# Decoder layer with attention, state-space scan and routed experts

A Trainium2 kernel in raw Bass, and a series of changes to it. Each change is traced through the code, then its result is given.

The kernel runs as a chain of blocks: `project` makes the projections, convolution and scan inputs, `mix` runs attention and the scan, `close` applies the output projection, norms and shared expert, and `route` and `tiles` send tokens through 16 experts in 47 slot tiles of 128 rows. Each block gives every engine its own instruction stream. A `Track` is one semaphore per engine role to which each named instruction adds 1, in a fixed order of names per trip, and waits compute the count for a trip and a name; credits let the first trips pass. In `mix`, 64 steps are pipelined three deep (main, lag, last) with most buffers in pairs, and the attention output of even and odd steps uses the two halves of the first 256 columns of the one PSUM tensor `ob`. DMA loads have semaphores of their own, counted in sixteens.

## The inputs

The reference program's inputs, by name, type and shape:

~~~text
x: float32 [4, 512, 512]
ctx_1024: float32 [4, 512, 256]
L0_attn_Wq: float32 [512, 512]
L0_attn_bq: float32 [512]
L0_attn_Wk: float32 [512, 64]
L0_attn_bk: float32 [64]
L0_attn_Wv: float32 [512, 64]
L0_attn_bv: float32 [64]
L0_attn_Wo: float32 [512, 512]
L0_attn_bo: float32 [512]
L0_xattn_in_proj_w: float32 [512, 256]
L0_xattn_conv_w: float32 [512, 1, 4]
L0_xattn_conv_b: float32 [512]
L0_xattn_x_proj_w: float32 [48, 512]
L0_xattn_dt_proj_w: float32 [512, 16]
L0_xattn_dt_proj_b: float32 [512]
L0_xattn_A_log: float32 [512, 16]
L0_xattn_D: float32 [512]
L0_ffn_router_weight: float32 [16, 512]
L0_ffn_e_bias: float32 [16]
L0_ffn_w_up: float32 [16, 512, 256]
L0_ffn_w_down: float32 [16, 256, 512]
L0_ffn_shared_up: float32 [512, 1024]
L0_ffn_shared_down: float32 [1024, 512]
~~~

## The kernel

This version passes the check below. Parts that the changes do not touch are left out, as marked.

~~~python
import concourse.bass as bass
from concourse import mybir
from contextlib import ExitStack
F32 = mybir.dt.float32
BF16 = mybir.dt.bfloat16
I32 = mybir.dt.int32
U32 = mybir.dt.uint32
ALU = mybir.AluOpType
ACT = mybir.ActivationFunctionType
AX = mybir.AxisListType
P = 128
B, T, D = 4, 512, 512
DC = 256
H, KV, DH = 16, 2, 32
N, R, TAPS = 16, 16, 4
NT = T // P
KD = D // P
KC = DC // P
STEPS = B * H
HPK = H // KV
E, FE, FS = 16, 256, 1024
GR = 4
EPS = 1e-5
MASKED = -1e30
BIG = 1e30
SLOT_TILES = (B * T * 2 + E * (P - 1)) // P
SLOTS = SLOT_TILES * P
def settle(eng, sem):
    eng.sem_inc(sem, 1)
class Track:
    def __init__(self, nc, ctx, name, names, credit=0):
        self.sem = ctx.enter_context(nc.semaphore(name))
        self.index = {n: k for k, n in enumerate(names)}
        self.n, self.credit, self.next = len(names), credit, 0
    def start(self, eng):
        if self.credit:
            eng.sem_inc(self.sem, self.credit * self.n)
    def done(self, instruction, name):
        assert self.index[name] == self.next % self.n, (name, self.next % self.n)
        self.next += 1
        instruction.then_inc(self.sem, 1)
    def wait(self, eng, it, name):
        eng.wait_ge(self.sem, (it + self.credit) * self.n + self.index[name] + 1)
def project(nc, d, keep):
    ctx = ExitStack()
    with ctx:
        def sb(name, shape, dt=F32):
            return ctx.enter_context(nc.sbuf_tensor(name, shape, dt))
# ... lines 49 to 69 left out
        mean_var = sb("mean_var", [P, NT, 2])
        rstd = sb("rstd", [P, NT])
        q_stage = sb("q_stage", [P, KD, T])
        ctx_t = sb("ctx_t", [P, KC, T])
        xp = sb("xp", [P, KD, TAPS - 1 + T])
        xc = work(2)
        u = work(3)
        ex = sb("ex", [P, KD, T])
        ln = sb("ln", [P, KD, T])
        k_stage = ln[0:KV * DH, 0, :]
        dt_low = ex[0:R, 0, :]
        w1 = xp[:, :, TAPS - 1:]
        du_skip = x_n_t
        bank = [ctx.enter_context(nc.psum_tensor(f"pa{i}", [P, 512], F32)) for i in range(8)]
        s_w = ctx.enter_context(nc.semaphore("a_weights"))
        s_const = ctx.enter_context(nc.semaphore("a_const"))
        s_settle = ctx.enter_context(nc.semaphore("a_settle"))
        s_x = ctx.enter_context(nc.semaphore("a_x"))
        s_c = ctx.enter_context(nc.semaphore("a_ctx"))
        s_q = ctx.enter_context(nc.semaphore("a_q"))
        s_k = ctx.enter_context(nc.semaphore("a_k"))
        four = range(4)
        pe_t = Track(nc, ctx, "a_pe", [f"in{j}" for j in four] + [f"xT{k}" for k in four] + [f"q{m}" for m in four]
                     + ["k", "v", "low", "bc"] + [f"dt{j}" for j in four] + [f"du{l}" for l in four]
                     + [f"Du{l}" for l in four], 1)
        act_t = Track(nc, ctx, "a_act", [f"xp{j}" for j in four] + ["sd"] + [f"xT{k}" for k in four]
                      + ["silu", "low", "B", "C", "abs", "exp", "ln"] + [f"du{l}" for l in four] + [f"Du{l}" for l in four], 1)
        dve_t = Track(nc, ctx, "a_dve", [f"st{t}" for t in four] + [f"ag{t}" for t in four]
                      + [f"c{k}{j}" for k in range(TAPS) for j in four] + ["rstd"] + [f"xn{t}" for t in four]
                      + [f"q{m}" for m in four] + ["k", "v"] + [f"Du{j}" for j in four] + [f"dt{j}" for j in four]
                      + ["w1", "rest", "sum", "dt"], 1)
        pool_t = Track(nc, ctx, "a_pool", ["du"], 1)
        a_log_ready = ctx.enter_context(nc.semaphore("a_alog"))
        block = ctx.enter_context(nc.Block())
        WEIGHTS = 14
        @block.sync
        def _(sp):
            def load_batch(b):
                pe_t.wait(sp, b - 1, "xT3")
                sp.dma_start(xt[:, :, :], d["x"][b, :, :].rearrange("(t p) c -> p t c", p=P)).then_inc(s_x, 16)
                pe_t.wait(sp, b - 1, "in3")
                sp.dma_start(ctx_t[:, :, :], d["ctx_t"][b, :, :].rearrange("(k p) t -> p k t", p=P)).then_inc(s_c, 16)
            def w(out, in_):
                sp.dma_start(out, in_).then_inc(s_w, 16)
            w(w_in[:, :, :], d["w_in"].rearrange("(k p) n -> p k n", p=P))
            w(conv_w[:, :, :], d["conv_w"].rearrange("(k p) o n -> p k (o n)", p=P))
            w(wq[:, :, :], d["wq"].rearrange("(k p) n -> p k n", p=P))
            w(wk[:, :, :], d["wk"].rearrange("(k p) n -> p k n", p=P))
            w(wv[:, :, :], d["wv"].rearrange("(k p) n -> p k n", p=P))
            w(w_x[:, :, :], d["w_x"].rearrange("(k p) n -> p k n", p=P))
            w(w_dt[:, :], d["w_dt"])
            w(bk[:, :], d["bk"].rearrange("(n a) -> n a", a=1))
            w(bv[:, :], d["bv"].rearrange("(a n) -> a n", a=1).broadcast_to([P, KV * DH]))
            w(a_log[:, :, :], d["a_log"].rearrange("(k p) n -> p k n", p=P))
            for out, name in ((bq, "bq"), (conv_b, "conv_b"), (dt_b, "dt_b"), (skip_d, "skip_d")):
                w(out[:, :], d[name].rearrange("(p k) -> p k", p=P))
            with sp.Fori(0, B) as b:
                load_batch(b)
                dve_t.wait(sp, b, "q3")
                sp.dma_start(d["q_t"][b, :, :, :].rearrange("m p t -> p m t"), q_stage[:, :, :]).then_inc(s_q, 16)
                dve_t.wait(sp, b, "k")
                for kv in range(KV):
                    sp.dma_start(keep["k_t"][:, b * KV + kv, :], ln[kv * DH:(kv + 1) * DH, 0, :]).then_inc(s_k, 16)
            sp.wait_ge(s_q, 16 * B)
            sp.wait_ge(s_k, 32 * B)
        @block.gpsimd
        def _(pool):
            pool.memset(ident[:, :], 0.0).then_inc(s_const, 1)
            pool.wait_ge(s_const, 1)
            pool.affine_select(out=ident[:, :], in_=ident[:, :], compare_op=ALU.not_equal, fill=1.0, base=0,
                               pattern=[[-1, P]], channel_multiplier=1).then_inc(s_const, 1)
            pool.memset(keep["mask"][:, :], 0.0).then_inc(s_const, 1)
            pool.wait_ge(s_const, 3)
            pool.affine_select(out=keep["mask"][:, :], in_=keep["mask"][:, :], compare_op=ALU.is_ge, fill=MASKED,
                               base=0, pattern=[[-1, P]], channel_multiplier=1).then_inc(s_const, 1)
            pool.memset(xp[:, :, 0:TAPS - 1], 0.0).then_inc(s_const, 1)
            pool.memset(eps[:, :], EPS).then_inc(s_const, 1)
            pool.wait_ge(s_const, 6)
            pool.tensor_copy(keep["ident_bf"][:, :], ident[:, :]).then_inc(s_const, 1)
            pool_t.start(pool)
            with pool.Fori(0, B) as b:
                dve_t.wait(pool, b, "dt")
                act_t.wait(pool, b, "silu")
                pool.tensor_tensor(ex[:, :, :].rearrange("p a t -> p (a t)"),
                                   keep["dt"][:, b, :], u[:, :, :].rearrange("p a t -> p (a t)"), ALU.mult)\
                    .then_inc(pool_t.sem, 1)
        @block.tensor
        def _(pe):
            pe_t.start(pe)
            pe.wait_ge(s_w, 16 * WEIGHTS)
            pe.wait_ge(s_const, 7)
            def group(out, pairs):
                for n, (l, r) in enumerate(pairs):
                    last = pe.matmul(out, l, r, start=(n == 0), stop=(n == len(pairs) - 1))
                return last
            with pe.Fori(0, B) as b:
                pe.wait_ge(s_c, b * 16 + 16)
                for j in four:
                    if j == 0:
                        act_t.wait(pe, b - 1, "C")
                    if j == 2:
                        dve_t.wait(pe, b - 1, "dt3")
                    pe_t.done(group(bank[j][:, :], [(w_in[:, k, j * P:(j + 1) * P], ctx_t[:, k, :]) for k in range(KC)]), f"in{j}")
                for k in four:
                    if k == 0:
                        dve_t.wait(pe, b, "xn3")
# ... lines 176 to 199 left out
                for j in four:
                    if j >= 2:
                        dve_t.wait(pe, b, f"dt{j - 2}")
                    pe_t.done(pe.matmul(bank[2 + j % 2][:, :], w_dt[:, j * P:(j + 1) * P], dt_low, start=True, stop=True), f"dt{j}")
                pe.wait_ge(pool_t.sem, b + 2)
                for l in four:
                    if l == 0:
# ... lines 207 to 209 left out
                    else:
                        act_t.wait(pe, b, f"du{l - 2}")
                    for j in four:
                        last = pe.transpose(bank[4 + l % 2][:, j * P:(j + 1) * P], ex[:, j, l * P:(l + 1) * P], ident[:, :])
                    pe_t.done(last, f"du{l}")
                for l in four:
                    if l < 2:
                        dve_t.wait(pe, b, f"q{l + 2}")
                    else:
                        act_t.wait(pe, b, f"Du{l - 2}")
                    for j in four:
                        last = pe.transpose(bank[6 + l % 2][:, j * P:(j + 1) * P], du_skip[:, j, l * P:(l + 1) * P], ident[:, :])
                    pe_t.done(last, f"Du{l}")
        @block.scalar
        def _(act):
            act_t.start(act)
            act.wait_ge(s_w, 16 * WEIGHTS)
            act.wait_ge(s_const, 6)
            act.activation(a_log[:, :, :], a_log[:, :, :], ACT.Exp).then_inc(a_log_ready, 1)
            with act.Fori(0, B) as b:
                for j in four:
                    pe_t.wait(act, b, f"in{j}")
                    if j == 0:
                        dve_t.wait(act, b - 1, "rest")
                    act_t.done(act.activation(xp[:, j, TAPS - 1:], bank[j][:, :], ACT.Copy), f"xp{j}")
                dve_t.wait(act, b, "ag3")
                act_t.done(act.activation(rstd[:, :], mean_var[:, :, 1], ACT.Sqrt, bias=eps[:, 0:1]), "sd")
                for k in four:
                    pe_t.wait(act, b, f"xT{k}")
                    if k == 0:
                        pe_t.wait(act, b - 1, "Du3")
                    act_t.done(act.activation(x_n_t[:, k, :], bank[4 + k % 2][:, :], ACT.Copy), f"xT{k}")
                dve_t.wait(act, b, "c33")
                dve_t.wait(act, b - 1, "Du3")
                act.wait_ge(pool_t.sem, b + 1)
                act_t.done(act.activation(u[:, :, :], xc[:, :, :], ACT.Silu), "silu")
                pe_t.wait(act, b, "low")
# ... lines 247 to 251 left out
                dve_t.wait(act, b, "dt3")
                act_t.done(act.activation(ex[:, :, :], xc[:, :, :], ACT.Abs), "abs")
                act_t.wait(act, b, "abs")
                act_t.done(act.activation(ex[:, :, :], ex[:, :, :], ACT.Exp, scale=-1.0), "exp")
                act_t.wait(act, b, "exp")
                act.wait_ge(s_k, b * 32 + 32)
                act_t.done(act.activation(ln[:, :, :], ex[:, :, :], ACT.Ln, bias=1.0), "ln")
                for l in four:
                    pe_t.wait(act, b, f"du{l}")
                    act_t.done(act.activation(keep["du_t"][:, b, l * D:(l + 1) * D], bank[4 + l % 2][:, :], ACT.Copy), f"du{l}")
                for l in four:
                    pe_t.wait(act, b, f"Du{l}")
                    act_t.done(act.activation(keep["acc"][:, b, l * D:(l + 1) * D], bank[6 + l % 2][:, :], ACT.Copy), f"Du{l}")
        @block.vector
        def _(dve):
            dve_t.start(dve)
            dve.wait_ge(s_w, 16 * WEIGHTS)
            dve.wait_ge(s_const, 7)
            dve.wait_ge(a_log_ready, 1)
            for b in range(B):
                dve.tensor_scalar(keep["a_flat"][:, b * N * KD:(b + 1) * N * KD].rearrange("p (n k) -> p k n", k=KD),
                                  a_log[:, :, :], -1.0, None, ALU.mult).then_inc(a_log_ready, 1)
            with dve.Fori(0, B) as b:
                dve.wait_ge(s_x, b * 16 + 16)
                for t in four:
                    dve_t.done(dve.bn_stats(stats[:, t, :], xt[:, t, :]), f"st{t}")
                for t in four:
                    dve_t.wait(dve, b, f"st{t}")
                    settle(dve, s_settle)
                    dve_t.done(dve.bn_aggr(mean_var[:, t, :], stats[:, t, :]), f"ag{t}")
                for k in range(TAPS):
                    for j in four:
                        tap = TAPS - 1 - k
                        if k == 0:
                            act_t.wait(dve, b, f"xp{j}")
                            if j == 0:
                                pool_t.wait(dve, b - 1, "du")
                            ins = dve.tensor_scalar(xc[:, j, :], xp[:, j, tap:tap + T], conv_w[:, j, tap:tap + 1],
                                                    conv_b[:, j:j + 1], ALU.mult, ALU.add)
                        else:
                            dve_t.wait(dve, b, f"c{k - 1}{j}")
                            ins = dve.scalar_tensor_tensor(xc[:, j, :], xp[:, j, tap:tap + T], conv_w[:, j, tap:tap + 1],
                                                           xc[:, j, :], ALU.mult, ALU.add)
                        dve_t.done(ins, f"c{k}{j}")
                act_t.wait(dve, b, "sd")
# ... lines 297 to 301 left out
                for m in four:
                    pe_t.wait(dve, b, f"q{m}")
                    if m == 0:
                        dve.wait_ge(s_q, b * 16)
                    dve_t.done(dve.tensor_scalar(q_stage[:, m, :], bank[6 + m % 2][:, :], bq[:, m:m + 1], DH ** -0.5,
                                                 ALU.add, ALU.mult), f"q{m}")
# ... lines 308 to 330 left out
def mix(nc, d, keep):
    ctx = ExitStack()
    with ctx:
        def sb(name, shape, dt=F32):
            return ctx.enter_context(nc.sbuf_tensor(name, shape, dt))
        ident, ident_bf, mask = keep["ident"], keep["ident_bf"], keep["mask"]
        q_t = [sb(f"q_t{s}", [DH, T]) for s in range(2)]
        dbu_t = [sb(f"dbu_t{s}", [P, NT, D]) for s in range(2)]
        da = [sb(f"da{s}", [P, T]) for s in range(2)]
        state = [sb(f"state{s}", [P, KD, T]) for s in range(2)]
        PW = P * NT * (NT + 1) // 2
        prob = [sb(f"prob{s}", [P, PW]) for s in range(2)]
        prob_t = [sb(f"prob_t{s}", [P, T]) for s in range(2)]
        neg_max = [sb(f"neg_max{s}", [P, NT]) for s in range(2)]
        row_sum = [sb(f"row_sum{s}", [P, NT]) for s in range(3)]
        rinv = sb("rinv", [P, NT])
        zero = sb("zero", [P, 1, P])
        s_zero = ctx.enter_context(nc.semaphore("b_zero"))
        s_fill = ctx.enter_context(nc.semaphore("b_fill"))
        def pb(name):
            return ctx.enter_context(nc.psum_tensor(name, [P, 512], F32))
        sc = [pb(f"sc{i}") for i in range(2)]
        xb = [pb(f"xb{i}") for i in range(2)]
        yb = [pb(f"yb{i}") for i in range(2)]
        tb = pb("tb")
        ob = pb("ob")
        four = range(4)
        off = [P * j * (j + 1) // 2 for j in four]
        s_q = [ctx.enter_context(nc.semaphore(f"b_q{s}")) for s in range(2)]
        s_settle = ctx.enter_context(nc.semaphore("b_settle"))
        pe_m = Track(nc, ctx, "b_pe_main", [f"{w}{j}" for j in four for w in ("qk", "x")], 2)
        pe_l = Track(nc, ctx, "b_pe_lag", [f"{w}{j}" for j in four for w in ("pt", "y", "pv")], 2)
        act_m = Track(nc, ctx, "b_act_main", [f"{w}{j}" for j in four for w in ("a", "p")], 2)
        act_l = Track(nc, ctx, "b_act_lag", [f"pt{j}" for j in four], 2)
        dve_m = Track(nc, ctx, "b_dve_main", [f"{w}{j}" for j in four for w in ("max", "scan")], 2)
        dve_l = Track(nc, ctx, "b_dve_lag", [f"acc{j}" for j in four], 2)
        dve_2 = Track(nc, ctx, "b_dve_last", ["rinv", "out"], 2)
        pool_m = Track(nc, ctx, "b_pool", [f"m{l}" for l in four], 2)
        def run(eng, step, tail=True):
            step(0, 0, (True, False, False))
            step(1, 1, (True, True, False))
            with eng.Fori(2, STEPS - 1, 2) as i:
                step(i, 0, (True, True, True))
                step(i + 1, 1, (True, True, True))
            step(STEPS, 0, (False, True, True))
            step(STEPS + 1, 1, (False, False, True))
        block = ctx.enter_context(nc.Block())
        @block.sync
        def _(sp):
            def load(i, s):
                pe_m.wait(sp, i - 2, "qk3")
                sp.dma_start(q_t[s][:, :], d["q_rows"][i, :, :]).then_inc(s_q[s], 16)
            with sp.Fori(0, STEPS - 1, 2) as i:
                load(i, 0)
                load(i + 1, 1)
            sp.wait_ge(s_zero, 1)
            with sp.Fori(0, SLOT_TILES + 1) as n:
                sp.dma_start(d["sorted_tiles"][n, :, :].rearrange("p (a c) -> p a c", c=P),
                             zero[:, :, :].broadcast_to([P, D // P, P])).then_inc(s_fill, 16)
            sp.wait_ge(s_fill, 16 * (SLOT_TILES + 1))
        @block.gpsimd
        def _(pool):
            pool_m.start(pool)
            pool.memset(zero[:, :, :], 0.0).then_inc(s_zero, 1)
            def weigh(i, s):
                pe_m.wait(pool, i - 2, "x3")
                for l in four:
                    pool_m.done(pool.tensor_tensor(
                        dbu_t[s][:, l, :], keep["du_t"][:, i // N, l * D:(l + 1) * D],
                        keep["b_flat"][:, bass.ds(i * NT + l, 1)].broadcast_to([P, D]), ALU.mult), f"m{l}")
            with pool.Fori(0, STEPS - 1, 2) as i:
                weigh(i, 0)
                weigh(i + 1, 1)
        @block.tensor
        def _(pe):
            pe_m.start(pe)
            pe_l.start(pe)
            def step(i, s, parts):
                main, lag, _ = parts
                s1 = 1 - s
                for j in four:
                    if main:
                        if j == 0:
                            pe.wait_ge(s_q[s], i // 2 * 16 + 16)
                        act_m.wait(pe, i if j >= 2 else i - 1, f"p{(j - 2) % 4}")
                        n = (j + 1) * P
                        settle(pe, s_settle)
                        pe.matmul(sc[j % 2][:, 0:n], q_t[s][:, j * P:(j + 1) * P], keep["k_t"][:, i // HPK, 0:n],
                                  start=True, stop=False)
                        pe_m.done(pe.matmul(sc[j % 2][:, n - P:n], ident_bf[:, :], mask[:, :], start=False, stop=True), f"qk{j}")
                    if lag:
                        act_m.wait(pe, i - 1, f"p{j}")
                        act_l.wait(pe, i - 1 if j else i - 2, f"pt{(j - 1) % 4}")
                        for t in range(j + 1):
                            last = pe.transpose(tb[:, t * P:(t + 1) * P], prob[s1][:, off[j] + t * P:off[j] + (t + 1) * P], ident[:, :])
                        pe_l.done(last, f"pt{j}")
                    if main:
                        if j == 0:
                            pool_m.wait(pe, i, "m3")
                        dve_m.wait(pe, i if j >= 2 else i - 1, f"scan{(j - 2) % 4}")
                        for l in four:
                            last = pe.transpose(xb[j % 2][:, l * P:(l + 1) * P], dbu_t[s][:, l, j * P:(j + 1) * P], ident[:, :])
                        pe_m.done(last, f"x{j}")
                    if lag:
                        if j == 0:
                            dve_m.wait(pe, i - 1, "scan3")
                        dve_l.wait(pe, i - 1 if j >= 2 else i - 2, f"acc{(j - 2) % 4}")
                        for k in four:
                            last = pe.transpose(yb[j % 2][:, k * P:(k + 1) * P], state[s1][:, k, j * P:(j + 1) * P], ident[:, :])
                        pe_l.done(last, f"y{j}")
                        act_l.wait(pe, i - 1, f"pt{j}")
                        if j == 0:
                            dve_2.wait(pe, i - 2, "out")
                        for t in range(j + 1):
                            last = pe.matmul(ob[:, s1 * P + j * DH:s1 * P + (j + 1) * DH], prob_t[j % 2][:, t * P:(t + 1) * P],
                                             keep["v"][:, (i - 1) // HPK, t * DH:(t + 1) * DH], start=(t == 0), stop=(t == j))
                        pe_l.done(last, f"pv{j}")
            run(pe, step)
        @block.scalar
        def _(act):
            act_m.start(act)
            act_l.start(act)
            def step(i, s, parts):
                main, lag, _ = parts
                for j in four:
                    if main:
                        dve_m.wait(act, i if j >= 2 else i - 1, f"scan{(j - 2) % 4}")
                        act_m.done(act.activation(da[j % 2][:, :], keep["dt"][:, i // N, j * T:(j + 1) * T], ACT.Exp,
                                                  scale=keep["a_flat"][:, bass.ds(i * KD + j, 1)]), f"a{j}")
# ... lines 460 to 470 left out
        def _(dve):
            dve_m.start(dve)
            dve_l.start(dve)
            dve_2.start(dve)
            def step(i, s, parts):
                main, lag, last = parts
                if last:
                    pe_l.wait(dve, i - 2, "pv3")
                    dve_2.done(dve.reciprocal(rinv[:, :], row_sum[s][:, :]), "rinv")
                    dve_2.wait(dve, i - 2, "rinv")
                    dve_2.done(dve.tensor_tensor(
                        keep["attn"][:, (i - 2) // H, :].rearrange("p (t h c) -> p t h c", t=NT, h=H)[:, :, (i - 2) % H, :],
                        ob[:, s * P:(s + 1) * P].rearrange("p (t c) -> p t c", t=NT),
# ... lines 484 to 500 left out
def close(nc, d, keep):
    ctx = ExitStack()
    with ctx:
        def sb(name, shape, dt=F32):
            return ctx.enter_context(nc.sbuf_tensor(name, shape, dt))
        ident = keep["ident"]
        FK = FS // P
# ... lines 508 to 522 left out
        bank = [ctx.enter_context(nc.psum_tensor(f"pc{i}", [P, 512], F32)) for i in range(8)]
        four, eight = range(4), range(FK)
        s_w = ctx.enter_context(nc.semaphore("c_weights"))
        s_eps = ctx.enter_context(nc.semaphore("c_eps"))
        s_settle_dve = ctx.enter_context(nc.semaphore("c_settle_dve"))
        s_settle_pool = ctx.enter_context(nc.semaphore("c_settle_pool"))
        s_x = ctx.enter_context(nc.semaphore("c_x"))
# ... lines 530 to 541 left out
        def _(sp):
            def w(out, in_):
                sp.dma_start(out, in_).then_inc(s_w, 16)
            w(wo[:, :, :], d["wo"].rearrange("(k p) n -> p k n", p=P))
            w(bo[:, :], d["bo"].rearrange("(a n) -> a n", a=1).broadcast_to([P, D]))
            w(w_r[:, :, :], d["w_r"].rearrange("(k p) n -> p k n", p=P))
            w(s_up[:, :, :], d["s_up"].rearrange("(k p) n -> p k n", p=P))
            w(s_down[:, :, :], d["s_down"].rearrange("(k p) n -> p k n", p=P))
            with sp.Fori(0, B) as b:
                dve_t.wait(sp, b - 1, "base3")
                sp.dma_start(x1[:, :, :], d["x"][b, :, :].rearrange("(t p) c -> p t c", p=P)).then_inc(s_x, 16)
        @block.gpsimd
        def _(pool):
            pool_t.start(pool)
            pool.memset(eps[:, :], EPS).then_inc(s_eps, 1)
            pool.wait_ge(s_w, 5 * 16)
            pool.wait_ge(s_eps, 1)
            with pool.Fori(0, B) as b:
                pe_t.wait(pool, b - 1, "down3")
                settle(pool, s_settle_pool)
                pool_t.done(pool.tensor_copy(attn_b.rearrange("p t c -> p (t c)"), keep["attn"][:, b, :]), "attn")
                pool.wait_ge(s_x, b * 16 + 16)
                pool_t.done(pool.tensor_tensor(x1[:, :, :], x1[:, :, :],
                                               bo[:, :].rearrange("p (a c) -> p a c", a=1).broadcast_to([P, NT, D]), ALU.add), "xbo")
                dve_t.wait(pool, b, "n3")
                settle(pool, s_settle_pool)
                pool_t.done(pool.tensor_copy(keep["attn"][:, b, :], z[:, :, :].rearrange("p t c -> p (t c)")), "keep")
                for m in eight:
                    act_t.wait(pool, b, f"relu{m}")
                    pool_t.done(pool.tensor_tensor(h_t[:, m, :], relu[m % 2][:, :], relu[m % 2][:, :], ALU.mult), f"sq{m}")
        @block.tensor
        def _(pe):
            pe_t.start(pe)
            pe.wait_ge(s_w, 5 * 16)
            def group(out, pairs):
                for n, (l, r) in enumerate(pairs):
                    last = pe.matmul(out, l, r, start=(n == 0), stop=(n == len(pairs) - 1))
                return last
            with pe.Fori(0, B) as b:
                pool_t.wait(pe, b, "attn")
                for k in four:
                    act_t.wait(pe, b if k >= 2 else b - 1, f"{'aT' if k >= 2 else 'nT'}{(k - 2) % 4}")
# ... lines 584 to 621 left out
        def _(act):
            act_t.start(act)
            act.wait_ge(s_eps, 1)
            with act.Fori(0, B) as b:
                pe_t.wait(act, b - 1, f"up{FK - 1}")
                for k in four:
                    pe_t.wait(act, b, f"aT{k}")
                    act_t.done(act.activation(tr[:, k, :], bank[k % 2][:, :], ACT.Copy), f"aT{k}")
                dve_t.wait(act, b, "ag13")
                act_t.done(act.activation(rstd[:, :], mean_var[:, :, 1], ACT.Sqrt, bias=eps[:, 0:1]), "sd1")
                dve_t.wait(act, b, "z3")
                act_t.done(act.activation(z[:, :, :], z[:, :, :], ACT.Silu), "silu")
                dve_t.wait(act, b, "ag23")
                act_t.done(act.activation(rstd[:, :], mean_var[:, :, 1], ACT.Sqrt, bias=eps[:, 0:1]), "sd2")
                for k in four:
                    pe_t.wait(act, b, f"nT{k}")
                    act_t.done(act.activation(tr[:, k, :], bank[k % 2][:, :], ACT.Copy), f"nT{k}")
                for m in eight:
                    pe_t.wait(act, b, f"up{m}")
                    pool_t.wait(act, b if m >= 2 else b - 1, f"sq{(m - 2) % FK}")
                    act_t.done(act.activation(relu[m % 2][:, :], bank[6 + m % 2][:, :], ACT.Relu), f"relu{m}")
        @block.vector
        def _(dve):
            dve_t.start(dve)
            dve.wait_ge(s_eps, 1)
            def norm(b, n, src, names):
                for t in four:
                    dve_t.wait(dve, b, src(t))
                    if t == 0 and n == 1:
                        pass
                    dve_t.done(dve.bn_stats(stats[:, t, :], x1[:, t, :]), f"st{n}{t}")
                for t in four:
                    dve_t.wait(dve, b, f"st{n}{t}")
                    settle(dve, s_settle_dve)
                    dve_t.done(dve.bn_aggr(mean_var[:, t, :], stats[:, t, :]), f"ag{n}{t}")
                act_t.wait(dve, b, f"sd{n}")
                dve_t.done(dve.reciprocal(rstd[:, :], rstd[:, :]), f"rstd{n}")
                dve_t.wait(dve, b, f"rstd{n}")
                if n == 1:
                    pool_t.wait(dve, b - 1, "keep")
                    pe_t.wait(dve, b - 1, "nT3")
                else:
                    pe_t.wait(dve, b, "zT3")
                for t in four:
                    dve_t.done(dve.tensor_scalar(z[:, t, :], x1[:, t, :], mean_var[:, t, 0:1], rstd[:, t:t + 1],
                                                 ALU.subtract, ALU.mult), names(t))
            with dve.Fori(0, B) as b:
                pool_t.wait(dve, b, "xbo")
                for t in four:
                    pe_t.wait(dve, b, f"wo{t}")
# ... lines 672 to 686 left out
def experts(nc, d, keep):
    ctx = ExitStack()
    with ctx:
        def sb(name, shape, dt=F32):
            return ctx.enter_context(nc.sbuf_tensor(name, shape, dt))
        ident = keep["ident"]
        TT = B * NT
        GS = E // GR
        FK = FE // P
# ... lines 696 to 716 left out
        s_w = ctx.enter_context(nc.semaphore("d_weights"))
        s_b = ctx.enter_context(nc.semaphore("d_bias"))
        s_done = ctx.enter_context(nc.semaphore("d_routed"))
        s_sc = ctx.enter_context(nc.semaphore("d_scatter"))
        with ExitStack() as inner:
            route(nc, d, keep, inner, dict(w_up=w_up, w_down=w_down, prob=prob, hot=hot, weight=weight, slot_i=slot_i,
                                           expert_i=expert_i, bias=bias, s_w=s_w, s_b=s_b, s_done=s_done, s_sc=s_sc))
        with ExitStack() as inner:
            tiles(nc, d, keep, inner, dict(w_up=w_up, w_down=w_down, weight=weight, slot_i=slot_i, expert_i=expert_i))
def route(nc, d, keep, ctx, r):
    TT, GS = B * NT, E // GR
    def sb(name, shape, dt=F32):
        return ctx.enter_context(nc.sbuf_tensor(name, shape, dt))
# ... lines 730 to 749 left out
    psum = [ctx.enter_context(nc.psum_tensor(f"pr{i}", [P, TT * E], F32)) for i in range(2)]
    s_c = ctx.enter_context(nc.semaphore("d_const"))
    s_ch = ctx.enter_context(nc.semaphore("d_chain"))
    s_e = ctx.enter_context(nc.semaphore("d_exp"))
    s_cnt = ctx.enter_context(nc.semaphore("d_count"))
    s_pre = ctx.enter_context(nc.semaphore("d_prefix"))
    block = ctx.enter_context(nc.Block())
    @block.sync
    def _(sp):
        sp.dma_start(r["bias"][:, :], d["e_bias"].rearrange("(a n) -> a n", a=1).broadcast_to([P, E])).then_inc(r["s_b"], 16)
        for e in range(E):
            sp.dma_start(r["w_up"][:, e, :].rearrange("p (k n) -> p k n", k=KD),
                         d["w_up"][e, :, :].rearrange("(k p) n -> p k n", p=P)).then_inc(r["s_w"], 16)
            sp.dma_start(r["w_down"][:, e, :].rearrange("p (k n) -> p k n", k=FE // P),
                         d["w_down"][e, :, :].rearrange("(k p) n -> p k n", p=P)).then_inc(r["s_w"], 16)
        sp.wait_ge(r["s_w"], 16 * 2 * E)
        sp.wait_ge(r["s_b"], 16)
    @block.scalar
    def _(act):
        act.activation(prob, keep["logits"][:, :, :].rearrange("p b (t e) -> p (b t) e", t=NT), ACT.Exp, scale=-1.0).then_inc(s_e, 1)
    @block.gpsimd
    def _(pool):
        pool.memset(before_bf[:, :], 1.0).then_inc(s_c, 1)
        pool.wait_ge(s_c, 1)
        pool.affine_select(out=before_bf[:, :], in_=before_bf[:, :], compare_op=ALU.is_ge, fill=0.0, base=-1,
                           pattern=[[1, P]], channel_multiplier=-1).then_inc(s_c, 1)
        pool.memset(ones_bf[:, :], 1.0).then_inc(s_c, 1)
        pool.memset(ones[:, :], 1.0).then_inc(s_c, 1)
        pool.memset(base[:, 0, :], 0.0).then_inc(s_c, 1)
        pool.iota(falling[:, :], [[-1, E]], base=E, channel_multiplier=0, allow_small_or_imprecise_dtypes=True).then_inc(s_c, 1)
        pool.iota(row_start[:, :], [[P, E]], base=0, channel_multiplier=0, allow_small_or_imprecise_dtypes=True).then_inc(s_c, 1)
        pool.iota(tile_id[:, :], [[1, SLOT_TILES]], base=0, channel_multiplier=0, allow_small_or_imprecise_dtypes=True).then_inc(s_c, 1)
        pool.wait_ge(r["s_done"], 1)
        for k in range(2):
            for t in range(TT):
                pool.indirect_dma_start(out=d["sorted_x"], out_offset=bass.IndirectOffsetOnAxis(ap=r["slot_i"][:, k, t:t + 1], axis=0),
                                        in_=keep["attn"][:, t // NT, (t % NT) * D:(t % NT + 1) * D], in_offset=None)\
                    .then_inc(r["s_sc"], 16)
        pool.wait_ge(r["s_sc"], 16 * 2 * TT)
    @block.tensor
    def _(pe):
        pe.wait_ge(s_c, 8)
        pe.wait_ge(s_cnt, 1)
        pe.matmul(psum[0][:, :], before_bf[:, :], count_bf[:, :], start=True, stop=True).then_inc(s_pre, 1)
        pe.matmul(psum[1][:, :], ones_bf[:, :], count_bf[:, :], start=True, stop=True).then_inc(s_pre, 1)
# ... lines 795 to 876 left out
def tiles(nc, d, keep, ctx, r):
    def sb(name, shape, dt=F32):
        return ctx.enter_context(nc.sbuf_tensor(name, shape, dt))
    ident = keep["ident"]
    FK = FE // P
    TT = B * NT
# ... lines 883 to 888 left out
    bank = [ctx.enter_context(nc.psum_tensor(f"pe{i}", [P, 512], F32)) for i in range(8)]
    s_x = [ctx.enter_context(nc.semaphore(f"e_x{s}")) for s in range(2)]
    s_y = [ctx.enter_context(nc.semaphore(f"e_y{s}")) for s in range(2)]
    s_g = [ctx.enter_context(nc.semaphore(f"e_g{s}")) for s in range(2)]
    s_o = ctx.enter_context(nc.semaphore("e_out"))
# ... lines 894 to 901 left out
    LAST = SLOT_TILES - 1
    assert LAST % 2 == 0
    block = ctx.enter_context(nc.Block())
    def run(eng, step):
        step(-1, 1, (True, False, False))
        step(0, 0, (True, True, False))
        with eng.Fori(1, LAST, 2) as i:
            step(i, 1, (True, True, True))
            step(i + 1, 0, (True, True, True))
        step(LAST + 1, 1, (False, False, True))
    @block.sync
    def _(sp):
        def load(i, s):
            pe_x.wait(sp, i - 2, "xT")
            sp.dma_start(x_in[s], d["sorted_tiles"][i, :, :]).then_inc(s_x[s], 16)
        def store(i, s):
            act_l.wait(sp, i, "y")
            sp.dma_start(d["sorted_y_tiles"][i, :, :], y[s]).then_inc(s_y[s], 16)
        load(0, 0)
        load(1, 1)
        with sp.Fori(0, LAST - 1, 2) as i:
            load(i + 2, 0)
            store(i, 0)
            load(i + 3, 1)
            store(i + 1, 1)
        store(LAST, 0)
        with sp.Fori(0, B) as b:
            for t in range(NT):
                pair.wait(sp, b * NT + t, "second")
                sp.dma_start(d["out"][b, t * P:(t + 1) * P, :], keep["acc"][:, b, t * D:(t + 1) * D]).then_inc(s_o, 16)
        sp.wait_ge(s_o, 16 * TT)
    @block.gpsimd
    def _(pool):
        pool.wait_ge(s_y[0], 16 * (LAST // 2 + 1))
        pool.wait_ge(s_y[1], 16 * (LAST // 2))
        for t in range(TT):
            pair.wait(pool, t - 2, "second")
            for k in range(2):
                pool.indirect_dma_start(out=back[2 * (t % 2) + k], out_offset=None, in_=d["sorted_y"],
                                        in_offset=bass.IndirectOffsetOnAxis(ap=r["slot_i"][:, k, t:t + 1], axis=0))\
                    .then_inc(s_g[t % 2], 16)
    @block.tensor
    def _(pe):
        for track in (pe_m, pe_x, pe_l):
            track.start(pe)
        def expert(i):
            return pe.value_load(r["expert_i"][0:1, bass.ds(i, 1)], min_val=0, max_val=E - 1)
        def step(i, s, parts):
            ahead, main, lag = parts
            s1 = 1 - s
            if lag:
                dve_m.wait(pe, i - 1, "sq")
                dve_l.wait(pe, i - 3, "hT")
                for f in range(FK):
                    last = pe.transpose(bank[4 + s1][:, f * P:(f + 1) * P], h[s1][:, f * P:(f + 1) * P], ident[:, :])
                pe_l.done(last, "hT")
            if main:
                e = expert(i)
                act_x.wait(pe, i, "xT")
                dve_m.wait(pe, i - 2, "relu")
                for k in range(KD):
                    last = pe.matmul(bank[2 + s][:, 0:FE], x_t[s][:, k * P:(k + 1) * P], r["w_up"][:, e, k * FE:(k + 1) * FE],
                                     start=(k == 0), stop=(k == KD - 1))
                pe_m.done(last, "up")
            if lag:
                e = expert(i - 1)
                dve_l.wait(pe, i - 1, "hT")
                act_l.wait(pe, i - 3, "y")
                for f in range(FK):
                    last = pe.matmul(bank[6 + s1][:, :], h_t[s1][:, f * P:(f + 1) * P], r["w_down"][:, e, f * D:(f + 1) * D],
                                     start=(f == 0), stop=(f == FK - 1))
                pe_l.done(last, "down")
            if ahead:
                pe.wait_ge(s_x[s1], ((i + 1) // 2) * 16 + 16)
                act_x.wait(pe, i - 1, "xT")
                for k in range(KD):
                    last = pe.transpose(bank[s1][:, k * P:(k + 1) * P], x_in[s1][:, k * P:(k + 1) * P], ident[:, :])
                pe_x.done(last, "xT")
        run(pe, step)
    @block.scalar
    def _(act):
        act_x.start(act)
        act_l.start(act)
        def step(i, s, parts):
            ahead, main, lag = parts
            s1 = 1 - s
            if lag:
                pe_l.wait(act, i - 1, "down")
                if s1 == 0:
                    act.wait_ge(s_y[0], (i - 1) // 2 * 16)
                else:
                    act.wait_ge(s_y[1], (i - 1) // 2 * 16)
                act_l.done(act.activation(y[s1], bank[6 + s1][:, :], ACT.Copy), "y")
            if ahead:
                pe_x.wait(act, i + 1, "xT")
                pe_m.wait(act, i - 1, "up")
                act_x.done(act.activation(x_t[s1], bank[s1][:, :], ACT.Copy), "xT")
        run(act, step)
# ... lines 1000 to 1026 left out
def decoder_layer(nc, d):
    with ExitStack() as ctx:
        def sb(name, shape, dt=F32):
            return ctx.enter_context(nc.sbuf_tensor(name, shape, dt))
# ... lines 1031 to 1038 left out
        with ExitStack() as scan:
            def sb2(name, shape, dt=F32):
                return scan.enter_context(nc.sbuf_tensor(name, shape, dt))
# ... lines 1042 to 1054 left out
def kernel(**inputs):
# ... lines 1056 to 1059 left out
    def channels(v):
        return v.reshape(KD, P).T
# ... lines 1062 to 1069 left out
        "w_r": a["L0_ffn_router_weight"].T, "e_bias": a["L0_ffn_e_bias"],
        "w_up": a["L0_ffn_w_up"], "w_down": a["L0_ffn_w_down"],
        "s_up": a["L0_ffn_shared_up"], "s_down": a["L0_ffn_shared_down"],
    }
    nc = bacc.Bacc("TRN2", target_bir_lowering=False, num_devices=1)
    arrays, d = {}, {}
    for name, v in ins.items():
        v = np.ascontiguousarray(v)
        arrays[f"in_{name}"] = v
        d[name] = nc.dram_tensor(f"in_{name}", v.shape, mybir.dt.from_np(v.dtype), kind="ExternalInput").ap()
    d["out"] = nc.dram_tensor("out_dram", (B, T, D), F32, kind="ExternalOutput").ap()
    d["q_t"] = nc.dram_tensor("q_scratch", (B, KD, P, T), F32, kind="Internal").ap()
    d["q_rows"] = d["q_t"].rearrange("b m (h c) t -> (b m h) c t", c=DH)
    rows = (SLOT_TILES + 1) * P
    d["sorted_x"] = nc.dram_tensor("sorted_x", (rows, D), F32, kind="Internal").ap()
    d["sorted_tiles"] = d["sorted_x"].rearrange("(n p) c -> n p c", p=P)
    d["sorted_y"] = nc.dram_tensor("sorted_y", (SLOTS, D), F32, kind="Internal").ap()
    d["sorted_y_tiles"] = d["sorted_y"].rearrange("(n p) c -> n p c", p=P)
    decoder_layer(nc, d)
    r = run_bass_kernel_spmd(nc, [arrays], core_ids=[0])
    return r.results[0]["out_dram"]
~~~

## The check

Each version is built for the chip and then run in the instruction-level simulator with its race detector on. The run must end, and the outputs must be finite and agree with the reference within bounds. A version can fail by a data race (a PSUM bank conflict among them), a semaphore race, a deadlock, NaN or inf, wrong values, a read of memory that it has not written, or a refusal by the build. The simulator fills memory that was never written with NaN and refuses most reads of bytes that still belong to an earlier tile.

## Change 1, to the kernel above

~~~diff
--- before.py
+++ after.py
@@ -101,7 +101,7 @@
         pool_t = Track(nc, ctx, "a_pool", ["du"], 1)
         a_log_ready = ctx.enter_context(nc.semaphore("a_alog"))
         block = ctx.enter_context(nc.Block())
-        WEIGHTS = 14
+        WEIGHTS = 15
         @block.sync
         def _(sp):
             def load_batch(b):
@@ -156,7 +156,7 @@
         @block.tensor
         def _(pe):
             pe_t.start(pe)
-            pe.wait_ge(s_w, 16 * WEIGHTS)
+            pe.wait_ge(s_w, 16 * (WEIGHTS - 1))
             pe.wait_ge(s_const, 7)
             def group(out, pairs):
                 for n, (l, r) in enumerate(pairs):
@@ -223,7 +223,7 @@
         @block.scalar
         def _(act):
             act_t.start(act)
-            act.wait_ge(s_w, 16 * WEIGHTS)
+            act.wait_ge(s_w, 16 * (WEIGHTS - 1))
             act.wait_ge(s_const, 6)
             act.activation(a_log[:, :, :], a_log[:, :, :], ACT.Exp).then_inc(a_log_ready, 1)
             with act.Fori(0, B) as b:
@@ -265,7 +265,7 @@
         @block.vector
         def _(dve):
             dve_t.start(dve)
-            dve.wait_ge(s_w, 16 * WEIGHTS)
+            dve.wait_ge(s_w, 16 * (WEIGHTS - 1))
             dve.wait_ge(s_const, 7)
             dve.wait_ge(a_log_ready, 1)
             for b in range(B):
@@ -356,7 +356,7 @@
         ob = pb("ob")
         four = range(4)
         off = [P * j * (j + 1) // 2 for j in four]
-        s_q = [ctx.enter_context(nc.semaphore(f"b_q{s}")) for s in range(2)]
+        s_q = ctx.enter_context(nc.semaphore("b_q"))
         s_settle = ctx.enter_context(nc.semaphore("b_settle"))
         pe_m = Track(nc, ctx, "b_pe_main", [f"{w}{j}" for j in four for w in ("qk", "x")], 2)
         pe_l = Track(nc, ctx, "b_pe_lag", [f"{w}{j}" for j in four for w in ("pt", "y", "pv")], 2)
@@ -379,7 +379,7 @@
         def _(sp):
             def load(i, s):
                 pe_m.wait(sp, i - 2, "qk3")
-                sp.dma_start(q_t[s][:, :], d["q_rows"][i, :, :]).then_inc(s_q[s], 16)
+                sp.dma_start(q_t[s][:, :], d["q_rows"][i, :, :]).then_inc(s_q, 16)
             with sp.Fori(0, STEPS - 1, 2) as i:
                 load(i, 0)
                 load(i + 1, 1)
@@ -411,7 +411,7 @@
                 for j in four:
                     if main:
                         if j == 0:
-                            pe.wait_ge(s_q[s], i // 2 * 16 + 16)
+                            pe.wait_ge(s_q, i * 16 + 16)
                         act_m.wait(pe, i if j >= 2 else i - 1, f"p{(j - 2) % 4}")
                         n = (j + 1) * P
                         settle(pe, s_settle)
@@ -440,7 +440,7 @@
                         pe_l.done(last, f"y{j}")
                         act_l.wait(pe, i - 1, f"pt{j}")
                         if j == 0:
-                            dve_2.wait(pe, i - 2, "out")
+                            dve_2.wait(pe, i - 3, "out")
                         for t in range(j + 1):
                             last = pe.matmul(ob[:, s1 * P + j * DH:s1 * P + (j + 1) * DH], prob_t[j % 2][:, t * P:(t + 1) * P],
                                              keep["v"][:, (i - 1) // HPK, t * DH:(t + 1) * DH], start=(t == 0), stop=(t == j))
@@ -1083,7 +1083,7 @@
     rows = (SLOT_TILES + 1) * P
     d["sorted_x"] = nc.dram_tensor("sorted_x", (rows, D), F32, kind="Internal").ap()
     d["sorted_tiles"] = d["sorted_x"].rearrange("(n p) c -> n p c", p=P)
-    d["sorted_y"] = nc.dram_tensor("sorted_y", (SLOTS, D), F32, kind="Internal").ap()
+    d["sorted_y"] = nc.dram_tensor("sorted_y", (rows, D), F32, kind="Internal").ap()
     d["sorted_y_tiles"] = d["sorted_y"].rearrange("(n p) c -> n p c", p=P)
     decoder_layer(nc, d)
     r = run_bass_kernel_spmd(nc, [arrays], core_ids=[0])
~~~

The change renumbers `WEIGHTS`, replaces the two `s_q` semaphores in `mix` by one, moves the `dve_2` wait before `pv0` to `i - 3`, and enlarges `sorted_y`. Two things are to be checked: whether `s_q` at `i * 16 + 16` implies that load `i` has fully landed in `q_t[s]`, and whether the matmuls into one half of `ob` may run beside the `out` read of the other.

`pe_m` has 8 names and credit 2, so `pe_m.start` adds 16. `pe_m.wait(sp, i - 2, "qk3")` asks for 8i + 7, that is 7 for load 0 and 15 for load 1. Both pass on credits, so both loads are issued with no completion between them. Each fills a [32, 512] tile, spread over 16 DMA engines that each post their own +1. In step 0 PE waits for `s_q` at 16 before `qk0` reads `q_t[0]`. The DMA page of the Trainium skill says that these engines finish independently: 10 increments of load 0 and 6 of load 1 also make 16, with part of `q_t[0]` missing.

`ob` is one 2 KiB bank. In step 2, `dve_2.wait(pe, i - 3, "out")` asks for (-1 + 2) × 2 + 2 = 4, exactly the credits, so `pv0` on `ob[:, 128:160]` may run beside the `out` read of `ob[:, 0:128]`. This is a second fault, but it first arises in step 2, behind the wait of step 0.

`16 * (WEIGHTS - 1)` is still 224, for 14 loads.

Verdict: it fails with a semaphore race.

Result: the version failed with a semaphore race.

~~~text
SemaphoreRace: PE (I-966) waits for semaphore $114 b_q >= 16, which can be met by SP (I-800) (incremented it to 16) and also by SP (I-812) (incremented it to 32): on hardware the wait may pass after either.
~~~

## Change 2, to the kernel above

~~~diff
--- before.py
+++ after.py
@@ -440,7 +440,7 @@
                         pe_l.done(last, f"y{j}")
                         act_l.wait(pe, i - 1, f"pt{j}")
                         if j == 0:
-                            dve_2.wait(pe, i - 2, "out")
+                            dve_2.wait(pe, i - 3, "out")
                         for t in range(j + 1):
                             last = pe.matmul(ob[:, s1 * P + j * DH:s1 * P + (j + 1) * DH], prob_t[j % 2][:, t * P:(t + 1) * P],
                                              keep["v"][:, (i - 1) // HPK, t * DH:(t + 1) * DH], start=(t == 0), stop=(t == j))
@@ -1083,7 +1083,7 @@
     rows = (SLOT_TILES + 1) * P
     d["sorted_x"] = nc.dram_tensor("sorted_x", (rows, D), F32, kind="Internal").ap()
     d["sorted_tiles"] = d["sorted_x"].rearrange("(n p) c -> n p c", p=P)
-    d["sorted_y"] = nc.dram_tensor("sorted_y", (SLOTS, D), F32, kind="Internal").ap()
+    d["sorted_y"] = nc.dram_tensor("sorted_y", (rows, D), F32, kind="Internal").ap()
     d["sorted_y_tiles"] = d["sorted_y"].rearrange("(n p) c -> n p c", p=P)
     decoder_layer(nc, d)
     r = run_bass_kernel_spmd(nc, [arrays], core_ids=[0])
~~~

The change makes the tensor engine wait before `pv0` for `out` of step `i - 3` instead of `i - 2`, and gives `sorted_y` `rows` rows. Two things are to be checked: whether `out` of step `i - 3` is the last read of the `ob` half being overwritten, and whether matmuls into that half may overlap the vector engine's read of the other half of the bank.

In step `i` the tensor engine writes step `i - 1` into half `s1` of `ob`. The previous contents of that half belong to step `i - 3`, which has the same parity, and the vector engine reads them in its `out` of step `i - 3`. The new wait names that `out`, so the bytes being overwritten have been read.

`ob` is a [128, 512] fp32 tensor, 2 KiB per partition, so both halves lie in one bank. `dve_2` has 2 names and credit 2, so its start adds 4. In step 2 the wait asks for (2 - 3 + 2) × 2 + 1 + 1 = 4, which the credits alone meet. `pv0` then writes `ob[:, 128:160]` on all 128 partitions. In its own step 2 the vector engine, after `pe_l.wait(dve, i - 2, "pv3")` for step 0, reads `ob[:, 0:128]`. The other waits on vector tracks that step 2 makes ahead of this `pv0` name `scan2` and `scan3` of step 1 and `acc2` of step 0, none of them `out` of step 0.

The PSUM page of the Trainium skill states that two engines on one bank and quadrant collide even at disjoint columns. The matmul and the read can collide.

Verdict: it fails with a data race.

Result: the version failed with a data race.

~~~text
PsumBankConflict: PSUM bank conflict (core 0): PE WRITE(ob) and the earlier DVE READ(ob) both use PSUM bank 7, partitions 0-31, and nothing orders them: the earlier instruction is DVE instruction #214 and engine PE is only synchronized with DVE instructions through #211. Two engines may not access one 2048-byte PSUM bank within the same 32-partition quadrant at the same time, reads included and whether or not their bytes overlap (here partitions 0-127 on DVE and 0-127 on PE): the bank is one single-ported RAM per partition and the hardware does not arbitrate. On trn2 the NEFF runs to completion and NRT reports TRAINIUM_NC_ERROR_TYPE_PSUM_COLLISION (NRT_EXEC_COMPLETED_WITH_ERR, code 1004), a colliding read can return corrupted data and a colliding Activation or DVE write is mostly dropped; measured for every pairing of a PE write, an Activation read or write and a DVE read or write in one block, clean across quadrants and across banks. Order the two with a semaphore wait, or put them on different banks. (neuron-cc's scheduler fences such pairs, in a pass concourse does not run; Tile serializes the accesses to each PSUM bank.)
[cut]
~~~

## Change 3, to the kernel above

~~~diff
--- before.py
+++ after.py
@@ -652,7 +652,6 @@
                     dve_t.done(dve.bn_stats(stats[:, t, :], x1[:, t, :]), f"st{n}{t}")
                 for t in four:
                     dve_t.wait(dve, b, f"st{n}{t}")
-                    settle(dve, s_settle_dve)
                     dve_t.done(dve.bn_aggr(mean_var[:, t, :], stats[:, t, :]), f"ag{n}{t}")
                 act_t.wait(dve, b, f"sd{n}")
                 dve_t.done(dve.reciprocal(rstd[:, :], rstd[:, :]), f"rstd{n}")
@@ -956,17 +955,17 @@
                     last = pe.transpose(bank[4 + s1][:, f * P:(f + 1) * P], h[s1][:, f * P:(f + 1) * P], ident[:, :])
                 pe_l.done(last, "hT")
             if main:
-                e = expert(i)
                 act_x.wait(pe, i, "xT")
                 dve_m.wait(pe, i - 2, "relu")
+                e = expert(i)
                 for k in range(KD):
                     last = pe.matmul(bank[2 + s][:, 0:FE], x_t[s][:, k * P:(k + 1) * P], r["w_up"][:, e, k * FE:(k + 1) * FE],
                                      start=(k == 0), stop=(k == KD - 1))
                 pe_m.done(last, "up")
             if lag:
-                e = expert(i - 1)
                 dve_l.wait(pe, i - 1, "hT")
                 act_l.wait(pe, i - 3, "y")
+                e = expert(i - 1)
                 for f in range(FK):
                     last = pe.matmul(bank[6 + s1][:, :], h_t[s1][:, f * P:(f + 1) * P], r["w_down"][:, e, f * D:(f + 1) * D],
                                      start=(f == 0), stop=(f == FK - 1))
@@ -1083,7 +1082,7 @@
     rows = (SLOT_TILES + 1) * P
     d["sorted_x"] = nc.dram_tensor("sorted_x", (rows, D), F32, kind="Internal").ap()
     d["sorted_tiles"] = d["sorted_x"].rearrange("(n p) c -> n p c", p=P)
-    d["sorted_y"] = nc.dram_tensor("sorted_y", (SLOTS, D), F32, kind="Internal").ap()
+    d["sorted_y"] = nc.dram_tensor("sorted_y", (rows, D), F32, kind="Internal").ap()
     d["sorted_y_tiles"] = d["sorted_y"].rearrange("(n p) c -> n p c", p=P)
     decoder_layer(nc, d)
     r = run_bass_kernel_spmd(nc, [arrays], core_ids=[0])
~~~

The change removes `settle` before `bn_aggr` in `close`, moves both `expert` loads in `tiles` behind the waits, and gives `sorted_y` `rows` rows. Two things are to be checked: whether `bn_aggr` reads `stats[:, t, :]` only after its `bn_stats` with the `dve_t` wait alone between them, and whether the `up` and `down` matmuls stay held by their waits with `value_load` in between.

In `norm`, `dve_t.done` attaches the increment for `st{n}{t}` to the `bn_stats` that writes `stats[:, t, :]`, so it fires when that instruction completes. `dve_t.wait(dve, b, f"st{n}{t}")` asks for `(it + self.credit) * self.n + self.index[name] + 1`, the count which that increment reaches, and stands directly before `bn_aggr`. The removed call was `eng.sem_inc(sem, 1)`, which waits for nothing. The VectorE page of the Trainium skill asks for a semaphore between a write and a read on this engine, and that wait remains.

On the tensor engine the order is now `act_x.wait(pe, i, "xT")`, `dve_m.wait(pe, i - 2, "relu")`, `e = expert(i)`, then the `up` matmuls. Both waits still precede every `up` matmul in one instruction stream. `value_load` reads `expert_i` and writes neither `x_t`, `h_t` nor a bank, and it comes later than before, so it cannot see the table sooner. In the lag part `e = expert(i - 1)` follows the `dve_l` and `act_l` waits and precedes its use in `w_down`.

The stores to the longer `sorted_y` still name tiles 0 to 46.

Verdict: it passes the check.

Result: the version passed the check.
